# A change to a kernel

A Trainium2 kernel in raw Bass. Each change is traced through the code before it is run; then its result is given, and at the end why.

## The inputs

From the reference program:

~~~python
kernel_name = 'mk_vit_tower_d1_tok_img768_r4_e5d518'
~~~

The reference program's inputs, by name, type and shape:

~~~text
x: float32 [16, 2, 128, 128]
L0_tok_proj_w: float32 [192, 512]
L0_tok_proj_b: float32 [192]
L0_tok_pos_emb: float32 [1, 64, 192]
L0_attn_in_proj_w: float32 [768, 192]
L0_attn_conv_w: float32 [384, 1, 4]
L0_attn_conv_b: float32 [384]
L0_attn_x_proj_w: float32 [80, 384]
L0_attn_dt_proj_w: float32 [384, 48]
L0_attn_dt_proj_b: float32 [384]
L0_attn_A_log: float32 [384, 16]
L0_attn_D: float32 [384]
L0_attn_out_proj_w: float32 [192, 384]
L0_attn_alpha: float32 [384]
L0_attn_feature_gating: float32 [384]
L0_ffn_gate_w: float32 [8, 192]
L0_ffn_w1: float32 [8, 512, 192]
L0_ffn_w2: float32 [8, 192, 512]
L0_ffn_w3: float32 [8, 512, 192]
L0_ffn_ws1: float32 [512, 192]
L0_ffn_ws2: float32 [192, 512]
L0_ffn_ws3: float32 [512, 192]
~~~

## The kernel

This version passes the check below. Parts that the changes do not touch are left out, as marked.

~~~python
import numpy as np
import concourse.bass as bass
import concourse.mybir as mybir
from concourse.alu_op_type import AluOpType as ALU
from contextlib import ExitStack
F32 = mybir.dt.float32
F32R = mybir.dt.float32r
I32 = mybir.dt.int32
U32 = mybir.dt.uint32
ACT = mybir.ActivationFunctionType
AX = mybir.AxisListType
B, C_IN, IMG, PATCH = 16, 2, 128, 16
S = (IMG // PATCH) ** 2
D = 192
DA, DB = 128, D - 128
PD = C_IN * PATCH * PATCH
PK = PD // 128
T = B * S
TT = T // 128
G = 2
GT = T // G
GB = B // G
TPG = TT // G
I = 384
IC = I // 128
N = 16
# ... lines 27 to 29 left out
NB = N // NQ
PAIRS = TPG // 2
SLICES = NB * PAIRS
UNIT = 2 * NQ * 128
# ... lines 34 to 39 stand in the diff
HC = HID // 128
SLOT_TILES = (2 * T + E * 127) // 128
TILES = TT + SLOT_TILES
ROW = 2 * DA + 4
FIRST_EXPERT, WEIGHT, TOKEN = 2 * DA, 2 * DA + 1, 2 * DA + 3
# ... lines 45 to 47 left out
def program(nc, xT_d, projT_d, projb_d, pos_d, inT_d, par_d, xpT_d, dtT_d, outT_d, gateT_d, w13T_d, w2T_d, out_d):
    ctx = ExitStack()
    with ctx:
        def sb(name, shape, dt=F32):
            return ctx.enter_context(nc.sbuf_tensor(name, shape, dt))
        def sem(name):
            return ctx.enter_context(nc.semaphore(name))
        c_d = nc.dram_tensor("c_scratch", [G, NB, TPG, NQ, 128], F32).ap()
        rows_d = nc.dram_tensor("rows_scratch", [SLOT_TILES * 128, ROW], F32).ap()
        front_at = -(-nc.sbuf_base // 32) * 32
        sb("front_memory", [128, 3584])
        at = [front_at]
        def place(name, shape, dt=F32):
            size = -(-4 * int(np.prod(shape[1:])) // 32) * 32
            t = nc.alloc_sbuf_tensor_at(name, shape, dt, offset=at[0])
            at[0] += size
            return t
# ... lines 65 to 68 left out
        dtT = place("dtT", [R, I])
        posb = place("posb", [128, D])
# ... lines 71 to 77 stand in the diff
        sb("late_memory", [128, LATE])
        at[0] = late_at
        steps_and_inputs = place("dt_uT", [128, G, 2, IC, GT])
# ... lines 81 to 90 left out
        at[0] = late_at
        w13 = place("w13", [128, E + 1, 3, 2 * HID], F32R)
        assert at[0] == w13_end
        w13_raw = []
        for e in range(E + 1):
            at[0] = late_at + 4 * W13 * e + 4 * 2 * HID
# ... lines 97 to 103 stand in the diff
        te = place("te", [128, SLOT_TILES], I32)
        info = place("info", [128, SLOT_TILES, ROW - 2 * DA])
# ... lines 106 to 113 left out
        outT = sb("outT", [128, IC, D])
# ... lines 115 to 117 left out
        ones = sb("ones", [128, 128])
        before = sb("before", [128, 128])
        iota_i = sb("iota_i", [128, SLOT_TILES], I32)
# ... lines 121 to 126 stand in the diff
        mv = sb("mv", [128, TT, 2])
        veps = sb("veps", [128, TT])
        rstd = sb("rstd", [128, TT])
        xnT = sb("xnT", [128, 2, T])
# ... lines 131 to 138 stand in the diff
        ixf = place("ixf", [128, 2, TT])
        hot = place("hot", [128, 2, TT, E])
        mcum = place("mcum", [128, E, TT + 1])
# ... lines 142 to 153 left out
        sg = sb("sg", [128, G, IC, GT])
        msum = sb("msum", [128, E, TT + 1])
        same_expert = sb("same_expert", [128, E, TT + 1])
        token_i = sb("token_i", [128, TT + 1], I32)
        at[0] = sg_at
# ... lines 159 to 166 left out
        ps = ctx.enter_context(nc.psum_tensor("ps", [128, 8, 512], F32))
# ... lines 168 to 173 left out
        ld_w2s = sem("ld_w2s")
        raw_ld = [sem(f"raw_ld{v}") for v in range(2 * (E + 1))]
        high_ok = sem("high_ok")
        low_ok = sem("low_ok")
# ... lines 178 to 181 left out
        consts_ok = sem("consts_ok")
        patch_mm = sem("patch_mm")
        h0_ok = sem("h0_ok")
        aggr_ok = sem("aggr_ok")
        rstd_ok = sem("rstd_ok")
        xn_ok = sem("xn_ok")
        ends_ok = sem("ends_ok")
        xn_tr = sem("xn_tr")
        xnT_ok = sem("xnT_ok")
        in_mm = sem("in_mm")
        pads_ok = sem("pads_ok")
        hidden_ok = sem("hidden_ok")
# ... lines 194 to 217 left out
        dbu_mm = sem("dbu_mm")
        scan_ok = sem("scan_ok")
        cs_ok = sem("cs_ok")
        nsum_mm = sem("nsum_mm")
        yT_ok = sem("yT_ok")
        ysum_mm = sem("ysum_mm")
        y_ok = sem("y_ok")
        op_mm = sem("op_mm")
        h1_ok = sem("h1_ok")
        zero_ok = sem("zero_ok")
# ... lines 228 to 233 stand in the diff
        rank_mm = sem("rank_mm")
# ... lines 235 to 239 left out
        x_high_ok = sem("x_high_ok")
        x_low_ok = sem("x_low_ok")
        up_a = sem("up_a")
        up_c = sem("up_c")
        sa_ok = sem("sa_ok")
        hm_ok = sem("hm_ok")
# ... lines 246 to 252 left out
        token_ok = sem("token_ok")
# ... lines 254 to 261 stand in the diff
        def of_unit(n):
            return n // (IC * SLICES), n // SLICES % IC, n % SLICES
# ... lines 264 to 267 left out
        def yT(z):
# ... lines 269 to 317 stand in the diff
                    step(j * 2 + s, s % 2, False)
            for s in range(TILES - 2, TILES + 1):
                step(s, s % 2, True)
        @block.sync
        def _(sp):
            xT_v = xT_d.rearrange("(k p) t -> p k t", p=128)
            for t in range(TPG):
                sp.dma_start(xT[:, :, 128 * t:128 * (t + 1)], xT_v[:, :, 128 * t:128 * (t + 1)]).then_inc(ld_x[t], 16)
            sp.dma_start(xT[:, :, GT:T], xT_v[:, :, GT:T]).then_inc(ld_x[TPG], 16)
            def load_half(v):
                e, half = HALVES[v]
                if half == 0:
                    sp.dma_start(w13_raw[e][:, 0, :], w13T_d[e, 0:DA, :]).then_inc(raw_ld[v], 16)
                else:
                    for rows in (slice(0, DB), slice(DB, 128)):
                        sp.dma_start(w13_raw[e][rows, 1, :], w13T_d[e, DA:D, :]).then_inc(raw_ld[v], 16)
# ... lines 334 to 354 left out
            def load_w2(e):
                sp.dma_start(w2[:, e, :].rearrange("p (c d) -> p c d", c=HC),
                             w2T_d[e].rearrange("(c p) d -> p c d", p=128)).then_inc(ld_w2 if e else ld_w2s, 16)
            LAST = UNITS - SLICES
            sp.wait_ge(dbu_mm, IC * SLICES)
            sp.wait_ge(u_ok, G * IC)
            for v in range(IN_SCAN):
                load_half(v)
# ... lines 363 to 394 stand in the diff
            def store_shared(n):
                sp.wait_ge(ysb_ok, n + 1)
                sp.dma_start(sum_v[n], ysb[:, n % 2, :]).then_inc(y_st[n % 2], 16)
# ... lines 398 to 400 left out
            sp.wait_ge(scat_st, 16 * 2 * TT)
# ... lines 402 to 413 left out
            sp.wait_ge(sum_st, 16 * SLOT_TILES)
# ... lines 415 to 420 stand in the diff
            g, i, s = of_unit(n)
            pool.wait_ge(scan_ok, n + 1)
            if i == 0 and s % PAIRS == 0:
                pool.wait_ge(c_ld[s // PAIRS], 16 * (g + 1))
            pool.tensor_tensor(states[:, n % SLOTS, :], states[:, n % SLOTS, :], c_all[:, s, :],
                               ALU.mult).then_inc(cs_ok, 1)
        def inputs_of(eng, g, i):
            eng.wait_ge(dt_ok, IC * g + i + 1)
            end = dt[:, g, i, S - 1::S]
# ... lines 430 to 433 left out
        def _(pool):
            link = [0]
            def chain(ins):
                link[0] += 1
                ins.then_inc(pool_c, 1)
                pool.wait_ge(pool_c, link[0])
# ... lines 440 to 463 left out
            for n in range(UNITS):
# ... lines 465 to 467 left out
                if n in (36, 38):
                    pool.wait_ge(cs_ok, n + 1)
                    low_part(pool, (n - 36) // 2)
                    pool.wait_ge(low_ok, (n - 34) // 2)
# ... lines 472 to 484 stand in the diff
                    pool.indirect_dma_start(
                        out=rows_d, out_offset=bass.IndirectOffsetOnAxis(ap=pos_i[:, k, t:t + 1], axis=0),
                        in_=xn[:, t, :], in_offset=None).then_inc(scat_st, 16)
            def add_result(n, s, r):
                pool.tensor_copy(token_r[:, r:r + 1], token[:, n]).then_inc(token_ok, 1)
                pool.wait_ge(ysb_ok, s + 1)
                wait(pool, sum_st, s * 16 + 16 * -TT)
# ... lines 492 to 502 left out
                    add_result(bass.ds(j * 2 + n, 1), j * 2 + (n + TT), n % 2)
# ... lines 504 to 512 stand in the diff
        def _(act):
            link = [0]
            def chain(ins):
                link[0] += 1
                ins.then_inc(act_c, 1)
                act.wait_ge(act_c, link[0])
# ... lines 519 to 531 left out
            for z in range(0, SLOT_TILES, 4):
                end = min(z + 4, SLOT_TILES)
# ... lines 534 to 590 left out
            def y_transposed(z):
                act.wait_ge(nsum_mm, SLICES * (z + 1))
                if z >= 2:
                    act.wait_ge(ysum_mm, z - 1)
                act.activation(yT(z), summed_banks(z), ACT.Copy).then_inc(yT_ok, 1)
# ... lines 596 to 624 left out
            for k in range(4, G * IC * NB):
# ... lines 626 to 646 left out
                if k == 18:
                    act.wait_ge(dbu_mm, IC * SLICES)
                    for v in range(IN_SCAN):
                        high_part(act, v)
                if k == 18:
                    act.wait_ge(hidden_ok, 4 * IC)
                    act.activation(sg[:, 1, :, :], sg[:, 1, :, :], ACT.Silu).then_inc(hidden_ok, 1)
# ... lines 654 to 665 stand in the diff
                act.activation(xs_high[:, r, :, :], source, ACT.Copy).then_inc(x_high_ok, 1)
            def silu(s, r):
                act.wait_ge(up_a, s + 1)
                wait(act, hm_ok, s - 1)
                act.activation(sa[:, r, :], ps[:, r, :], ACT.Silu).then_inc(sa_ok, 1)
            def h_copy(s, r):
                act.wait_ge(hm_tr, s + 1)
# ... lines 673 to 688 stand in the diff
            link = [0]
            def chain(ins):
                link[0] += 1
                ins.then_inc(dve_c, 1)
                dve.wait_ge(dve_c, link[0])
# ... lines 694 to 696 left out
            def moments(g, added):
                tiles = range(TPG * g, TPG * (g + 1))
# ... lines 699 to 703 left out
            def summed_rows(g, add, added, last_norm=None):
                tiles = range(TPG * g, TPG * (g + 1))
                for t in tiles:
                    add(t)
                    if t > tiles[0]:
                        statistics(t - 1, added)
                    if last_norm and t == tiles[last_norm[1]]:
                        normed(last_norm[0])
                moments(g, added)
            def normed(n):
                dve.wait_ge(rstd_ok, n + 1)
                for t in range(TPG * (n % G), TPG * (n % G) + TPG):
                    dve.tensor_scalar(xn[:, t, 0:D], h0[:, t, :], mv[:, t, 0:1], rstd[:, t:t + 1],
                                      ALU.subtract, ALU.mult).then_inc(xn_ok, 1)
                if n >= G:
                    dve.wait_ge(xn_ok, TPG * (n + 1))
                    tiles = slice(TPG * (n % G), TPG * (n % G) + TPG)
                    dve.tensor_copy(xn[:, tiles, D:2 * DA], xn[:, tiles, DA:D]).then_inc(ends_ok, 1)
# ... lines 722 to 777 left out
            def scanned(n):
# ... lines 779 to 782 left out
                dve.tensor_tensor_scan(
                    states[:, n % SLOTS, :], decays[:, n // PAIRS % DBUF, n % PAIRS, :, :, :].rearrange("p q n s -> p (q n s)"),
                    unit_banks(n).rearrange("p b n -> p (b n)"), 0.0, ALU.mult, ALU.add).then_inc(scan_ok, 1)
            def gated_sum(z):
                g, i = z // IC, z % IC
                dve.wait_ge(ysum_mm, z + 1)
                dve.wait_ge(gate_ok, g + 1)
                dve.tensor_tensor(sg[:, g, i, :], ps[:, YBANK, :], sg[:, g, i, :], ALU.mult).then_inc(y_ok, 1)
# ... lines 791 to 796 stand in the diff
                if n in (2, 4):
# ... lines 798 to 800 left out
                if n == 8:
# ... lines 802 to 808 stand in the diff
                if n in (35, 37, 39):
# ... lines 810 to 838 stand in the diff
                    hot[:, :, :, :].rearrange("p k t e -> p (k t) e"),
                    iota[:, 0:E].unsqueeze(1).to_broadcast([128, 2 * TT, E]),
                    ixf[:, :, :].rearrange("p k t -> p (k t)").unsqueeze(2).to_broadcast([128, 2 * TT, E]),
                    ALU.is_equal))
                chain(dve.tensor_tensor(msum[:, :, 1:].rearrange("p e t -> p t e"), hot[:, 0, :, :], hot[:, 1, :, :],
                                        ALU.add))
                dve.tensor_tensor_scan(mcum[:, :, :].rearrange("p e t -> p (e t)"),
                                       same_expert[:, :, :].rearrange("p e t -> p (e t)"),
# ... lines 847 to 860 stand in the diff
                dve.tensor_copy(rank[:, :, :], ranks[:, :, 0:TT].rearrange("p e t -> p t e"))
                chain(dve.tensor_copy(cnt[:, :], ranks[:, :, TT]))
                gt_v = gt[:, :].rearrange("p (e k) -> p e k", k=TT)
                chain(dve.tensor_tensor(gt_v, cnt[:, :].unsqueeze(2).to_broadcast([128, E, TT]),
                                        steps[:, :].unsqueeze(1).to_broadcast([128, E, TT]), ALU.is_gt))
                chain(dve.tensor_reduce(ntile[:, :], gt_v, AX.X, ALU.add))
                chain(dve.tensor_tensor_scan(tend[:, :], ones[:, 0:E], ntile[:, :], 0.0, ALU.mult, ALU.add))
                chain(dve.tensor_tensor(base[:, :], tend[:, :], ntile[:, :], ALU.subtract))
            def slots():
                chain(dve.tensor_scalar(base[:, :], base[:, :], 128.0, None, ALU.mult))
                chain(dve.tensor_tensor(rank[:, :, :], rank[:, :, :],
                                        base[:, :].unsqueeze(1).to_broadcast([128, TT, E]), ALU.add))
                for k in range(2):
                    last = dve.tensor_tensor(hot[:, k, :, :], hot[:, k, :, :], rank[:, :, :], ALU.mult)
                chain(last)
                chain(dve.tensor_reduce(posf[:, :, :], hot[:, :, :, :], AX.X, ALU.add))
                dve.tensor_copy(pos_i[:, :, :], posf[:, :, :]).then_inc(pos_ok, 1)
            def tile_experts():
                chain(dve.tensor_tensor(tcmp[:, :, :], iota[:, :].unsqueeze(2).to_broadcast([128, SLOT_TILES, E]),
                                        tend[:, :].unsqueeze(1).to_broadcast([128, SLOT_TILES, E]), ALU.is_ge))
                chain(dve.tensor_reduce(tef[:, :], tcmp[:, :, :], AX.X, ALU.add))
                chain(dve.tensor_scalar(tef[:, :], tef[:, :], float(E - 1), None, ALU.min))
                dve.tensor_copy(te[:, :], tef[:, :]).then_inc(te_ok, 1)
            def slot_weights():
# ... lines 885 to 893 left out
                dve.tensor_tensor(weight[:, :], chosen[:, 0, :], chosen[:, 1, :], ALU.add).then_inc(slots_ok, 1)
                dve.wait_ge(slots_ok, 1)
                for r in range(2):
                    dve.wait_ge(y_st[r], 16 * TT // 2)
# ... lines 898 to 904 stand in the diff
                                  ALU.subtract).then_inc(x_low_ok, 1)
            def gated(s, r):
                dve.wait_ge(up_c, s + 1)
                dve.wait_ge(sa_ok, s + 1)
                dve.tensor_tensor(hm[:, r, :], ps[:, 2 + r, :], sa[:, r, :], ALU.mult).then_inc(hm_ok, 1)
            def result(s, r):
                dve.wait_ge(down_mm, s + 1)
                if isinstance(s, int) and s < TT:
                    wait(dve, y_st[r], 16 * (s // 2))
                    dve.tensor_tensor(ysb[:, r, :], ps[:, 6 + r, 0:D], h0[:, s, :], ALU.add).then_inc(ysb_ok, 1)
                    return
                if not isinstance(s, int) or s >= TT + 2:
                    dve.wait_ge(sum_st, s * 16 + -16 * (TT + 1))
                n = slice(s - TT, s - TT + 1) if isinstance(s, int) else bass.ds(s + -TT, 1)
# ... lines 919 to 931 stand in the diff
            def transposes(n):
                g = n % G
# ... lines 934 to 942 stand in the diff
                if n >= G:
                    pe.wait_ge(ends_ok, n - G + 1)
                for q in range(TPG):
                    last = pe.transpose(ps[0:end, banks[1], 128 * q:128 * (q + 1)], xn[:, TPG * g + q, DA:DA + end],
                                        ident[:, :])
                last.then_inc(xn_tr, 1)
# ... lines 949 to 978 left out
            def b_transposes(g):
                pe.wait_ge(ssm_ok, g + 1)
                rows = slice(ROW_B, ROW_B + N)
# ... lines 982 to 1048 left out
            def summed(n):
                z, s = n // SLICES, n % SLICES
                pe.wait_ge(cs_ok, n + 1)
                if s == 0:
                    if z >= 2:
                        pe.wait_ge(yT_ok, z - 1)
                    else:
                        pe.wait_ge(uT_ok, 1) if z == 0 else pe.wait_ge(hidden_ok, 2 * IC + 1)
                for q in range(2):
                    t = 2 * (s % PAIRS) + q
                    for c in range(NQ):
                        at_state = (q * NQ + c) * 128
                        last = pe.matmul(summed_banks(z)[:, 128 * t:128 * (t + 1)],
                                         states[:, n % SLOTS, at_state:at_state + 128], ident[:, :],
# ... lines 1063 to 1091 stand in the diff
                if n in (34, 36, 38, 40):
                    output((n - 34) // 2)
# ... lines 1094 to 1105 left out
                if n in (26, 28, 30):
                    if n == 26:
# ... lines 1108 to 1121 stand in the diff
            def x_transposes(s, r):
                if isinstance(s, int) and s < TT:
                    return
                pe.wait_ge(xs_ld[r], s * 8 + (16 - 8 * r - 8 * TT))
                pe.wait_ge(x_low_ok, s)
                pe.transpose(ps[:, 4, 0:128], xs[:, r, 0:DA], ident[:, :])
                pe.transpose(ps[:, 4, 128:256], xs[:, r, DA:], ident[:, :]).then_inc(xs_tr, 1)
            def expert(weights, s):
                if isinstance(s, int) and s < TT:
# ... lines 1131 to 1150 stand in the diff
                for c in range(HC):
                    last = pe.transpose(ps[:, 5, 128 * c:128 * (c + 1)], hm[:, r, 128 * c:128 * (c + 1)], ident[:, :])
                last.then_inc(hm_tr, 1)
# ... lines 1154 to 1161 stand in the diff
                for c in range(HC):
# ... lines 1163 to 1193 stand in the diff
           L0_attn_x_proj_w, L0_attn_dt_proj_w, L0_attn_dt_proj_b, L0_attn_A_log, L0_attn_D, L0_attn_out_proj_w,
# ... lines 1195 to 1229 left out
~~~

## The check

Each version is built for the chip and then run in the instruction-level simulator with its race detector on. The run must end, and the outputs must be finite and agree with the reference within bounds. A version can fail by a data race, a semaphore race, a deadlock, NaN or inf, wrong values, a read of memory that it has not written, or a refusal by the build. The simulator fills memory that was never written with NaN and refuses most reads of bytes that still belong to an earlier tile.

## Change 1, to the kernel above

~~~diff
--- before.py
+++ after.py
@@ -34,6 +34,7 @@
 UNITS = G * IC * SLICES
 ROW_B, ROW_C, XP = 64, 96, 112
 SLOTS, DBUF = 4, 3
+STAGED = 3
 POOL_SLICES = 5
 E = 8
 HID = 512
@@ -71,7 +72,9 @@
         projb = place("projb", [128, D])
         assert at[0] <= front_at + 4 * 3584
         at[0] = front_at
-        ends_high = place("ends_high", [128, 2, 2 * HID], F32R)
+        ends_high = place("ends_high", [128, STAGED, 2 * HID], F32R)
+        xs_high = place("xs_high", [128, 2, 2, 128], F32R)
+        assert at[0] <= front_at + 4 * 3584
         W13 = 3 * 2 * HID
         LATE = 37376
         late_at = -(-nc.sbuf_base // 32) * 32
@@ -97,7 +100,6 @@
             w13_raw.append(place(f"w13_raw{e}", [128, 2, 2 * HID]))
         w2 = place("w2", [128, E + 1, HC * D])
         xs = place("xs", [128, 2, 2 * DA])
-        xs_high = place("xs_high", [128, 2, 2, 128], F32R)
         xs_low = place("xs_low", [128, 2, 2, 128], F32R)
         ysb = place("ysb", [128, 2, D])
         tef = place("tef", [128, SLOT_TILES])
@@ -121,6 +123,7 @@
         iota = sb("iota", [128, SLOT_TILES])
         steps = sb("steps", [128, TT])
         neghalf = sb("neghalf", [128, TPG])
+        negmean = sb("negmean", [128, TPG])
         h0 = sb("h0", [128, TT, D])
         xn = sb("xn", [128, TT, ROW])
         stats = sb("stats", [128, TT, 6])
@@ -131,8 +134,8 @@
         ssm_at = -(-nc.sbuf_base // 32) * 32
         ssm = sb("ssm", [XP, G, GT])
         at[0] = ssm_at
-        lg = place("lg", [128, TT, E])
-        sc = place("sc", [128, TT, E])
+        lg = place("lg", [128, TT, E + 2])
+        sc = place("sc", [128, TT, E + 2])
         red = place("red", [128, 4, TT])
         m8 = place("m8", [128, TT, 8])
         ix = place("ix", [128, TT, 8], U32)
@@ -228,6 +231,8 @@
         zero_st = sem("zero_st")
         ids_ok = sem("ids_ok")
         lg_mm = sem("lg_mm")
+        lg_ok = sem("lg_ok")
+        top_ok = sem("top_ok")
         lmax_ok = sem("lmax_ok")
         lexp_ok = sem("lexp_ok")
         mcum_ok = sem("mcum_ok")
@@ -254,8 +259,10 @@
         add_start = sem("add_start")
         spare_st = sem("spare_st")
         sum_st = sem("sum_st")
+        def pair_bank(p):
+            return ps[:, 2 * p + 1, 0:2 * D].rearrange("p (q d) -> p q d", q=2)
         def with_output_bank(t):
-            return ps[:, YBANK if t > TPG and t % 2 else FBANK, 0:D]
+            return ps[:, FBANK, 0:D] if t < TPG else pair_bank((t - TPG) // 2)[:, t % 2, :]
         ORDER = [(0, 0), (0, 1), (0, 2), (1, 0), (1, 1), (1, 2), (0, 3), (0, 4), (0, 5), (1, 3), (1, 4), (1, 5)]
         PROJ_BANK = [4, 5, 6, 7, 4, 5, 5, 6, 7, 7, 7, 7]
         YBANK, FBANK = 6, 7
@@ -269,49 +276,53 @@
             return xnT[:, z % 2, GT * (z // IC):GT * (z // IC + 1)]
         rows_v = rows_d.rearrange("(s p) d -> s p d", p=128)
         sum_v = out_d.rearrange("(s p) d -> s p d", p=128)
-        HALVES = [(0, 0), (0, 1), (1, 0), (2, 0), (2, 1), (3, 0), (3, 1), (1, 1)] + [
-            (e, half) for e in range(4, E + 1) for half in range(2)]
-        IN_SCAN, BY_POOL = 2, 10
+        HALVES = [(0, 0), (0, 1), (8, 0), (1, 0), (2, 0), (2, 1), (3, 0), (3, 1), (4, 1), (1, 1), (4, 0), (5, 0),
+                  (5, 1), (6, 0), (6, 1), (7, 0), (7, 1), (8, 1)]
+        IN_SCAN, BY_POOL = 2, 5
         ENDS = [v for v in range(len(HALVES)) if HALVES[v][1]]
         def converted_at(s):
-            first = IN_SCAN + 2 * (s + 1)
-            return range(first, min(first + 2, len(HALVES))) if s >= -1 else range(0)
+            first = CONVERTED + 2 * (s - FIRST_STEP)
+            return range(first, min(first + 2, len(HALVES)))
         def low_at(s):
-            first = BY_POOL + 2 * (s - 3)
-            return range(first, min(first + 2, len(HALVES))) if s >= 3 else range(0)
+            first = BY_POOL + 1 + 2 * (s - FIRST_STEP)
+            return range(first, min(first + 2, len(HALVES)))
         def high_part(act, v):
             e, half = HALVES[v]
             act.wait_ge(raw_ld[v], 16 * (1 + half))
             if half == 0:
                 act.activation(w13[:, e, 0, :], w13_raw[e][:, 0, :], ACT.Copy).then_inc(high_ok, 1)
                 return
-            slot = ENDS.index(v) % 2
-            if ENDS.index(v) >= 2:
-                act.wait_ge(low_ok, ENDS[ENDS.index(v) - 2] + 1)
+            slot = ENDS.index(v) % STAGED
+            if ENDS.index(v) >= STAGED:
+                act.wait_ge(low_ok, ENDS[ENDS.index(v) - STAGED] + 1)
             act.activation(ends_high[DB:, slot, :], w13_raw[e][DB:, 1, :], ACT.Copy)
             act.activation(w13[0:DB, e, 2, :], w13_raw[e][0:DB, 1, :], ACT.Copy).then_inc(high_ok, 1)
         def low_part(eng, v):
             e, half = HALVES[v]
             eng.wait_ge(high_ok, v + 1)
             wait(eng, low_ok, v)
-            rows, high = (slice(DB, 128), ends_high[DB:, ENDS.index(v) % 2, :].bitcast(F32)) if half else (
+            rows, high = (slice(DB, 128), ends_high[DB:, ENDS.index(v) % STAGED, :].bitcast(F32)) if half else (
                 slice(0, 128), w13[:, e, 0, :].bitcast(F32))
             eng.tensor_tensor(w13[rows, e, 1 + half, :], w13_raw[e][rows, half, :], high,
                               ALU.subtract).then_inc(low_ok, 1)
         def wait(eng, signal, count):
             if not isinstance(count, int) or count > 0:
                 eng.wait_ge(signal, count)
+        def early_x(s):
+            if s < 2:
+                return ps[:, YBANK:FBANK + 1, 128 * s:128 * (s + 1)]
+            return xnT[:, :, 128 * s:128 * (s + 1)]
         block = ctx.enter_context(nc.Block())
+        FIRST_STEP, CONVERTED = 2, 10
         LOOP_START = TT + 5
         assert (TILES - 2 - LOOP_START) % 2 == 0
-        def stage_loop(eng, parts, between=None):
+        def stage_loop(eng, parts, between):
             def step(s, r, ends):
                 for lag, part in parts:
                     if not ends or 0 <= s + lag < TILES:
                         part(s + lag, (r + lag) % 2)
-            for s in range(-2, LOOP_START):
-                if between:
-                    between(s)
+            for s in range(FIRST_STEP, LOOP_START):
+                between(s)
                 step(s, s % 2, True)
             with eng.Fori(0, (TILES - 2 - LOOP_START) // 2) as j:
                 for s in range(LOOP_START, LOOP_START + 2):
@@ -363,32 +374,41 @@
             sp.wait_ge(ysum_mm, IC)
             for e in range(2):
                 load_w2(e)
+            sp.wait_ge(ysum_mm, IC + 1)
+            load_half(2)
             sp.wait_ge(decay_ok, G * IC * NB)
             sp.wait_ge(dbu_mm, LAST)
-            load_half(2)
+            load_half(3)
             sp.wait_ge(cs_ok, LAST + 1)
             load_w2(2)
-            for v in (3, 4):
-                sp.wait_ge(dbu_mm, LAST + v - 1)
+            for v in (4, 5):
+                sp.wait_ge(dbu_mm, LAST + v - 2)
                 load_half(v)
             sp.wait_ge(cs_ok, LAST + 3)
             load_w2(3)
             load_w2(4)
-            for v in (5, 6):
-                sp.wait_ge(dbu_mm, LAST + v)
+            sp.wait_ge(dbu_mm, LAST + 5)
+            load_half(6)
+            sp.wait_ge(dbu_mm, LAST + 6)
+            load_half(7)
+            sp.wait_ge(scan_ok, UNITS - 4)
+            load_half(8)
+            sp.wait_ge(dbu_mm, UNITS)
+            sp.wait_ge(scan_ok, UNITS - 2)
+            for v in range(9, 13):
                 load_half(v)
+            sp.wait_ge(scan_ok, UNITS)
+            load_half(13)
+            sp.wait_ge(nsum_mm, UNITS - 3)
+            load_half(14)
+            sp.wait_ge(nsum_mm, UNITS)
+            for v in (15, 16):
+                load_half(v)
+            sp.wait_ge(ysum_mm, G * IC)
+            load_half(17)
             sp.wait_ge(cs_ok, UNITS - 2)
             for e in range(5, E + 1):
                 load_w2(e)
-            sp.wait_ge(cs_ok, UNITS)
-            for v in range(7, 12):
-                load_half(v)
-            sp.wait_ge(nsum_mm, UNITS)
-            for v in range(12, 16):
-                load_half(v)
-            sp.wait_ge(ysum_mm, G * IC)
-            for v in range(16, len(HALVES)):
-                load_half(v)
             def load_rows(n, r):
                 wait(sp, xs_tr, n - 1)
                 sp.dma_start(xs[:, r, :], rows_v[n][:, 0:2 * DA]).then_inc(xs_ld[r], 16)
@@ -415,6 +435,8 @@
         def inverse_deviation(pool, chain, n):
             pool.wait_ge(aggr_ok, n + 1)
             sl = slice(TPG * (n % G), TPG * (n % G) + TPG)
+            if n == G:
+                pool.tensor_scalar(negmean[:, :], mv[:, sl, 0], -1.0, None, ALU.mult)
             chain(pool.tensor_scalar(veps[:, sl], mv[:, sl, 1], EPS, 1.0, ALU.add, ALU.mult))
             pool.tensor_tensor(rstd[:, sl], veps[:, sl], neghalf[:, :], ALU.pow).then_inc(rstd_ok, 1)
         def weighted(pool, n):
@@ -472,13 +494,10 @@
                 if n == 42:
                     inverse_deviation(pool, chain, G)
             pool.wait_ge(cs_ok, UNITS)
-            for v in range(IN_SCAN, IN_SCAN + 3):
-                low_part(pool, v)
-            pool.wait_ge(low_ok, IN_SCAN + 3)
-            inverse_deviation(pool, chain, G + 1)
-            for v in range(IN_SCAN + 3, BY_POOL):
+            for v in range(IN_SCAN, BY_POOL):
                 low_part(pool, v)
             pool.wait_ge(low_ok, BY_POOL)
+            inverse_deviation(pool, chain, G + 1)
             pool.wait_ge(pos_ok, 1)
             for t in range(TT):
                 for k in range(2):
@@ -504,9 +523,10 @@
         def transposed_to_sbuf(act, n):
             g = n % G
             act.wait_ge(xn_tr, n + 1)
-            banks, end = ((2, 3), DB) if n < G else ((FBANK, 4), 128)
+            banks, end = ((2, 3), DB) if n < G else ((4 if n > G else YBANK, FBANK), 128)
             act.activation(xnT[:, 0, g * GT:(g + 1) * GT], ps[:, banks[0], :], ACT.Copy).then_inc(xnT_ok, 1)
-            act.activation(xnT[0:end, 1, g * GT:(g + 1) * GT], ps[0:end, banks[1], :], ACT.Copy).then_inc(xnT_ok, 1)
+            if n <= G:
+                act.activation(xnT[0:end, 1, g * GT:(g + 1) * GT], ps[0:end, banks[1], :], ACT.Copy).then_inc(xnT_ok, 1)
             if n >= G:
                 act.wait_ge(xnT_ok, 2 * (n + 1))
         @block.scalar
@@ -654,12 +674,22 @@
                     gate_ends(1)
                 if k % NB == NB - 1 and k >= 2 * NB - 1:
                     y_transposed(k // NB - 1)
+            high_part(act, 2)
+            act.wait_ge(rstd_ok, G + 1)
+            for t in range(TPG):
+                last = act.activation(xn[:, t, 0:D], h0[:, t, :], ACT.Identity, bias=negmean[:, t:t + 1])
+            chain(last)
+            for t in range(TPG):
+                last = act.activation(xn[:, t, 0:D], xn[:, t, 0:D], ACT.Copy, scale=rstd[:, t:t + 1]).then_inc(xn_ok, 1)
+            act.wait_ge(xn_ok, TPG * (G + 1))
+            act.activation(xn[:, 0:TPG, D:2 * DA], xn[:, 0:TPG, DA:D], ACT.Copy).then_inc(ends_ok, 1)
+            for v in (3, 4):
+                high_part(act, v)
             transposed_to_sbuf(act, G)
-            act.wait_ge(cs_ok, UNITS - 1)
             def x_high(s, r):
                 wait(act, up_c, s - 1)
                 if isinstance(s, int) and s < TT:
-                    source = xnT[:, :, 128 * s:128 * (s + 1)]
+                    source = early_x(s)
                 else:
                     act.wait_ge(xs_tr, s + (1 - TT))
                     source = ps[:, 4, 0:256].rearrange("p (k n) -> p k n", k=2)
@@ -673,16 +703,29 @@
                 act.activation(hT[:, r, :, :], ps[:, 5, :].rearrange("p (c n) -> p c n", c=HC),
                                ACT.Copy).then_inc(hT_ok, 1)
             def between(s):
-                if s == 0:
-                    act.wait_ge(dbu_mm, UNITS)
-                    y_transposed(G * IC - 1)
-                if s == 1:
-                    transposed_to_sbuf(act, G + 1)
-                if s == 2:
-                    act.wait_ge(lmax_ok, 1)
-                    act.activation(sc[:, :, :], lg[:, :, :], ACT.Exp).then_inc(lexp_ok, 1)
                 for v in converted_at(s):
                     high_part(act, v)
+            x_high(0, 0)
+            x_high(1, 1)
+            act.preload_act_table_set("silu_and_others")
+            for v in (5, 6):
+                high_part(act, v)
+            act.wait_ge(dbu_mm, UNITS)
+            y_transposed(G * IC - 1)
+            high_part(act, 7)
+            silu(0, 0)
+            high_part(act, 8)
+            x_high(2, 0)
+            silu(1, 1)
+            high_part(act, 9)
+            h_copy(0, 0)
+            transposed_to_sbuf(act, G + 1)
+            x_high(3, 1)
+            act.preload_act_table_set("natural_log_exp_and_others")
+            act.wait_ge(lmax_ok, 1)
+            act.activation(sc[:, :, :], lg[:, :, :], ACT.Exp).then_inc(lexp_ok, 1)
+            silu(2, 0)
+            h_copy(1, 1)
             stage_loop(act, [(1, silu), (2, x_high), (0, h_copy)], between)
         @block.vector
         def _(dve):
@@ -791,6 +834,10 @@
             def with_output(t):
                 dve.wait_ge(op_mm, t + 1)
                 dve.tensor_tensor(h0[:, t, :], with_output_bank(t), h0[:, t, :], ALU.add).then_inc(h1_ok, 1)
+            def pair_with_output(p):
+                dve.wait_ge(op_mm, TPG + p + 1)
+                tiles = slice(TPG + 2 * p, TPG + 2 * p + 2)
+                dve.tensor_tensor(h0[:, tiles, :], pair_bank(p), h0[:, tiles, :], ALU.add).then_inc(h1_ok, 1)
             time_step(0, 0)
             for n in range(UNITS):
                 scanned(n)
@@ -802,7 +849,7 @@
                     b_columns(1)
                 if n in (16, 17, 18):
                     time_step(1, n - 16)
-                if n % SLICES == SLICES - 2 and n >= SLICES:
+                if n >= SLICES and n % SLICES == (SLICES // 2 if n > UNITS - SLICES else SLICES - 2):
                     gated_sum(n // SLICES - 1)
                 if n in (34, 36, 38, 40):
                     with_output((n - 34) // 2)
@@ -810,29 +857,35 @@
                     statistics((n - 35) // 2, h1_ok)
                 if n == 41:
                     moments(0, h1_ok)
-                if n == 45:
-                    normed(G)
-            def over_e(ap):
-                return ap.unsqueeze(2).to_broadcast([128, TT, E])
             def second_rows():
-                gated_sum(G * IC - 1)
-                summed_rows(1, with_output, h1_ok)
+                for p in range(2):
+                    pair_with_output(p)
+                for t in range(TPG, TT):
+                    dve.wait_ge(h1_ok, TPG + (t - TPG) // 2 + 1)
+                    last = dve.bn_stats(stats[:, t, :], h0[:, t, :])
+                chain(last)
+                for t in range(TPG, TT):
+                    last = dve.bn_aggr(mv[:, t, :], stats[:, t, :])
+                last.then_inc(aggr_ok, 1)
+            def read_logits(g):
+                dve.wait_ge(lg_mm, g + 1)
+                tiles = slice(TPG * g, TPG * (g + 1))
+                dve.tensor_copy(lg[:, tiles, 0:E], ps[:, 4, 0:TPG * E].rearrange("p (t e) -> p t e", t=TPG)
+                                ).then_inc(lg_ok, 1)
+            def largest(g):
+                dve.wait_ge(lg_ok, g + 1)
+                for t in range(TPG * g, TPG * (g + 1)):
+                    last = dve.max(m8[:, t, :], lg[:, t, 0:E])
+                last.then_inc(top_ok, 1)
+            def largest_at(g):
+                dve.wait_ge(top_ok, g + 1)
+                for t in range(TPG * g, TPG * (g + 1)):
+                    last = dve.max_index(ix[:, t, :], m8[:, t, :], lg[:, t, 0:E])
+                chain(last)
             def shifted_logits():
-                dve.wait_ge(lg_mm, G)
-                chain(dve.tensor_copy(lg[:, :, :], ps[:, 4, 0:TT * E].rearrange("p (t e) -> p t e", t=TT)))
-                chain(dve.tensor_reduce(red[:, 0, :], lg[:, :, :], AX.X, ALU.max))
-                dve.tensor_tensor(lg[:, :, :], lg[:, :, :], over_e(red[:, 0, :]), ALU.subtract).then_inc(lmax_ok, 1)
-            def top_two():
-                dve.wait_ge(lexp_ok, 1)
-                chain(dve.tensor_reduce(red[:, 1, :], sc[:, :, :], AX.X, ALU.add))
-                chain(dve.reciprocal(red[:, 1, :], red[:, 1, :]))
-                chain(dve.tensor_tensor(sc[:, :, :], sc[:, :, :], over_e(red[:, 1, :]), ALU.mult))
-                for t in range(TT):
-                    last = dve.max(m8[:, t, :], sc[:, t, :])
-                chain(last)
-                for t in range(TT):
-                    last = dve.max_index(ix[:, t, :], m8[:, t, :], sc[:, t, :])
-                chain(last)
+                chain(dve.tensor_copy(lg[:, :, E:E + 2], m8[:, :, 0:2]))
+                dve.tensor_tensor(lg[:, :, :], lg[:, :, :], m8[:, :, 0:1].to_broadcast([128, TT, E + 2]),
+                                  ALU.subtract).then_inc(lmax_ok, 1)
             def one_hots():
                 chain(dve.tensor_copy(ixf[:, :, :], ix[:, :, 0:2].rearrange("p t k -> p k t")))
                 chain(dve.tensor_tensor(
@@ -847,14 +900,18 @@
                                        msum[:, :, :].rearrange("p e t -> p (e t)"), 0.0,
                                        ALU.mult, ALU.add).then_inc(mcum_ok, 1)
             def token_weights():
-                chain(dve.tensor_tensor(red[:, 2, :], m8[:, :, 0], m8[:, :, 1], ALU.add))
+                dve.wait_ge(lexp_ok, 1)
+                chain(dve.tensor_reduce(red[:, 1, :], sc[:, :, 0:E], AX.X, ALU.add))
+                chain(dve.reciprocal(red[:, 1, :], red[:, 1, :]))
+                chain(dve.tensor_tensor(sc[:, :, E:E + 2], sc[:, :, E:E + 2],
+                                        red[:, 1, :].unsqueeze(2).to_broadcast([128, TT, 2]), ALU.mult))
+                chain(dve.tensor_tensor(red[:, 2, :], sc[:, :, E], sc[:, :, E + 1], ALU.add))
                 chain(dve.tensor_scalar(red[:, 2, :], red[:, 2, :], 1e-20, None, ALU.add))
                 chain(dve.reciprocal(red[:, 2, :], red[:, 2, :]))
                 dve.wait_ge(ids_ok, 1)
                 dve.tensor_copy(xn[:, :, FIRST_EXPERT], ixf[:, 0, :])
-                for k in range(2):
-                    last = dve.tensor_tensor(xn[:, :, WEIGHT + k], m8[:, :, k], red[:, 2, :], ALU.mult)
-                chain(last)
+                chain(dve.tensor_tensor(xn[:, :, WEIGHT:WEIGHT + 2], sc[:, :, E:E + 2],
+                                        red[:, 2, :].unsqueeze(2).to_broadcast([128, TT, 2]), ALU.mult))
             def tile_counts():
                 dve.wait_ge(rank_mm, 1)
                 ranks = ps[:, 4, 0:E * (TT + 1)].rearrange("p (e t) -> p e t", e=E)
@@ -898,7 +955,7 @@
             def x_low(s, r):
                 dve.wait_ge(x_high_ok, s + 1)
                 if isinstance(s, int) and s < TT:
-                    source = xnT[:, :, 128 * s:128 * (s + 1)]
+                    source = early_x(s)
                 else:
                     source = ps[:, 4, 0:256].rearrange("p (k n) -> p k n", k=2)
                 dve.tensor_tensor(xs_low[:, r, :, :], source, xs_high[:, r, :, :].bitcast(F32),
@@ -919,13 +976,39 @@
                 dve.tensor_tensor(ysb[:, r, :], ps[:, 6 + r, 0:D], weight[:, n].to_broadcast([128, D]),
                                   ALU.mult).then_inc(ysb_ok, 1)
             def between(s):
-                for stage in {0: (second_rows,), 2: (shifted_logits, top_two), 3: (one_hots, token_weights),
-                              4: (tile_counts, slots), 5: (tile_experts,), TT + 1: (slot_weights,)}.get(s, ()):
-                    stage()
-                if s == 1:
-                    normed(G + 1)
+                if s == FIRST_STEP + 1:
+                    tile_experts()
+                if s == TT + 1:
+                    slot_weights()
                 for v in low_at(s):
                     low_part(dve, v)
+            read_logits(0)
+            dve.wait_ge(cs_ok, UNITS - 1)
+            x_low(0, 0)
+            x_low(1, 1)
+            largest(0)
+            largest_at(0)
+            gated_sum(G * IC - 1)
+            second_rows()
+            gated(0, 0)
+            x_low(2, 0)
+            normed(G + 1)
+            dve.wait_ge(xn_tr, G + 2)
+            dve.tensor_copy(xnT[:, 1, GT:T], ps[:, FBANK, :]).then_inc(xnT_ok, 1)
+            gated(1, 1)
+            low_part(dve, BY_POOL)
+            read_logits(1)
+            largest(1)
+            dve.wait_ge(top_ok, G)
+            largest_at(1)
+            shifted_logits()
+            one_hots()
+            token_weights()
+            tile_counts()
+            slots()
+            x_low(3, 1)
+            result(0, 0)
+            gated(2, 0)
             stage_loop(dve, [(1, gated), (2, x_low), (-1, result)], between)
         @block.tensor
         def _(pe):
@@ -934,9 +1017,13 @@
                 if n < G:
                     banks, end = (2, 3), DB
                 else:
-                    banks, end = (FBANK, 4), 128
+                    banks, end = (4 if n > G else YBANK, FBANK), 128
                 if n == 1:
                     pe.wait_ge(xnT_ok, 2)
+                if n == G:
+                    pe.wait_ge(y_ok, G * IC - 1)
+                if n == G + 1:
+                    pe.wait_ge(lg_ok, 1)
                 for q in range(TPG):
                     pe.wait_ge(xn_ok, TPG * n + q + 1)
                     pe.transpose(ps[:, banks[0], 128 * q:128 * (q + 1)], xn[:, TPG * g + q, 0:DA], ident[:, :])
@@ -1063,29 +1150,41 @@
                                          start=(s == 0 and q == 0 and c == 0), stop=True, is_transpose=True,
                                          skip_group_check=True)
                 last.then_inc(nsum_mm, 1)
-            def skip_and_sum(z):
+            def skip(z):
                 g, i = z // IC, z % IC
                 if z:
                     pe.wait_ge(y_ok, z)
                 else:
                     pe.wait_ge(hidden_ok, 2 * IC + 2)
+                if z == G * IC - 1:
+                    pe.wait_ge(x_low_ok, 2)
                 pe.matmul(ps[:, YBANK, :], diagD[:, i, :], hid[g][:, i, :], start=True, stop=True)
+            def sum_after_skip(z):
                 pe.wait_ge(yT_ok, z + 1)
                 for q in range(TPG):
                     last = pe.matmul(ps[:, YBANK, 128 * q:128 * (q + 1)], yT(z)[:, 128 * q:128 * (q + 1)], ident[:, :],
                                      start=False, stop=True, is_transpose=True, skip_group_check=True)
                 last.then_inc(ysum_mm, 1)
             def output(t):
-                g, q = t // TPG, t % TPG
-                if q == 0:
-                    pe.wait_ge(y_ok, IC * (g + 1))
-                    pe.wait_ge(xnT_ok, 2 * (G + 1)) if g else pe.wait_ge(hidden_ok, 4 * IC)
-                if g == 0 and t or g and q >= 2:
-                    pe.wait_ge(h1_ok, t - g)
+                if t == 0:
+                    pe.wait_ge(y_ok, IC)
+                    pe.wait_ge(hidden_ok, 4 * IC)
+                else:
+                    pe.wait_ge(h1_ok, t)
                 for i in range(IC):
-                    last = pe.matmul(with_output_bank(t), sg[:, g, i, 128 * q:128 * (q + 1)], outT[:, i, :],
+                    last = pe.matmul(with_output_bank(t), sg[:, 0, i, 128 * t:128 * (t + 1)], outT[:, i, :],
                                      start=(i == 0), stop=(i == IC - 1))
                 last.then_inc(op_mm, 1)
+            def pair_output(p, chunks):
+                pe.wait_ge(y_ok, IC + chunks[-1] + 1)
+                pe.wait_ge(scan_ok, UNITS - 1 + p)
+                for q in range(2):
+                    t = 2 * p + q
+                    for i in chunks:
+                        last = pe.matmul(with_output_bank(TPG + t), sg[:, 1, i, 128 * t:128 * (t + 1)], outT[:, i, :],
+                                         start=(i == 0), stop=True, skip_group_check=True)
+                if chunks[-1] == IC - 1:
+                    last.then_inc(op_mm, 1)
             LAG = SLOTS - 1
             for n in range(UNITS):
                 inputs(n)
@@ -1108,14 +1207,12 @@
                         pe.wait_ge(uT_ok, IC * G)
                     project(3 * IC + (n - 26) // 2)
                 if n >= SLICES + LAG and n % SLICES == LAG + 1:
-                    skip_and_sum(n // SLICES - 1)
-            transposes(G)
-            for n in range(UNITS - LAG, UNITS - 1):
-                summed(n)
+                    skip(n // SLICES - 1)
+                    sum_after_skip(n // SLICES - 1)
             def logits(g):
-                pe.wait_ge(xnT_ok, 2 * (G + G))
+                pe.wait_ge(xnT_ok, 2 * (G + g + 1))
                 for t in range(TPG * g, TPG * (g + 1)):
-                    o = ps[:, 4, t * E:(t + 1) * E]
+                    o = ps[:, 4, (t - TPG * g) * E:(t - TPG * g + 1) * E]
                     pe.matmul(o, xnT[:, 0, 128 * t:128 * (t + 1)], gateTa[:, :], start=True, stop=False)
                     last = pe.matmul(o, xnT[0:DB, 1, 128 * t:128 * (t + 1)], gateTb[:, :], start=False, stop=True)
                 last.then_inc(lg_mm, 1)
@@ -1131,20 +1228,26 @@
                     return weights[:, 0]
                 n = slice(s - TT, s - TT + 1) if isinstance(s, int) else bass.ds(s + -TT, 1)
                 return weights[:, 1:E + 1][:, pe.value_load(te[0:1, n], min_val=0, max_val=E - 1)]
+            def up_half(s, r, we, c):
+                high, low = xs_high[:, r, :, :], xs_low[:, r, :, :]
+                o = ps[:, 2 * c + r, :]
+                wh, wl, ends = (we[:, k, c * HID:(c + 1) * HID] for k in range(3))
+                pe.matmul(o, high[:, 0, :], wh, start=True, stop=False)
+                pe.matmul(o, high[:, 0, :], wl, start=False, stop=False)
+                pe.matmul(o, low[:, 0, :], wh, start=False, stop=False)
+                pe.matmul(o, low[:, 0, :], wl, start=False, stop=False)
+                pe.matmul(o, high[:, 1, :], ends, start=False, stop=False)
+                return pe.matmul(o, low[:, 1, :], ends, start=False, stop=True)
+            def up_first(s, r, we):
+                pe.wait_ge(x_low_ok, s + 1)
+                wait(pe, hm_ok, s - 1)
+                up_half(s, r, we, 0).then_inc(up_a, 1)
+            def up_second(s, r, we):
+                up_half(s, r, we, 1).then_inc(up_c, 1)
             def up(s, r):
                 we = expert(w13, s)
-                pe.wait_ge(x_low_ok, s + 1)
-                wait(pe, hm_ok, s - 1)
-                high, low = xs_high[:, r, :, :], xs_low[:, r, :, :]
-                for c, done in ((0, up_a), (1, up_c)):
-                    o = ps[:, 2 * c + r, :]
-                    wh, wl, ends = (we[:, k, c * HID:(c + 1) * HID] for k in range(3))
-                    pe.matmul(o, high[:, 0, :], wh, start=True, stop=False)
-                    pe.matmul(o, high[:, 0, :], wl, start=False, stop=False)
-                    pe.matmul(o, low[:, 0, :], wh, start=False, stop=False)
-                    pe.matmul(o, low[:, 0, :], wl, start=False, stop=False)
-                    pe.matmul(o, high[:, 1, :], ends, start=False, stop=False)
-                    pe.matmul(o, low[:, 1, :], ends, start=False, stop=True).then_inc(done, 1)
+                up_first(s, r, we)
+                up_second(s, r, we)
             def h_transposes(s, r):
                 pe.wait_ge(hm_ok, s + 1)
                 wait(pe, hT_ok, s)
@@ -1154,8 +1257,6 @@
             def down(s, r):
                 we = expert(w2, s)
                 pe.wait_ge(hT_ok, s + 1)
-                if isinstance(s, int) and s == 0:
-                    pe.wait_ge(h1_ok, TT)
                 if isinstance(s, int) and s == 1:
                     pe.wait_ge(xnT_ok, 2 * (G + 2))
                 wait(pe, ysb_ok, s - 1)
@@ -1163,31 +1264,44 @@
                     last = pe.matmul(ps[:, 6 + r, 0:D], hT[:, r, c, :], we[:, c * D:(c + 1) * D],
                                      start=(c == 0), stop=(c == HC - 1))
                 last.then_inc(down_mm, 1)
+            def ranks():
+                pe.wait_ge(mcum_ok, 1)
+                pe.wait_ge(consts_ok, 3)
+                o = ps[:, 4, 0:E * (TT + 1)]
+                pe.matmul(o, ones[:, :], mcum[:, :, :].rearrange("p e t -> p (e t)"), start=True, stop=True)
+                pe.matmul(o.rearrange("p (e t) -> p e t", e=E)[:, :, 0:TT], before[:, :], msum[:, :, 1:],
+                          start=False, stop=True, skip_group_check=True).then_inc(rank_mm, 1)
             def between(s):
-                if s == -1:
-                    pe.wait_ge(ld_w2s, 16)
-                    pe.wait_ge(low_ok, 2)
-                if s == 0:
-                    summed(UNITS - 1)
-                    skip_and_sum(G * IC - 1)
-                    for t in range(TPG, TT):
-                        output(t)
-                if s == 1:
-                    transposes(G + 1)
-                if s == 2:
-                    logits(0)
-                    logits(1)
-                if s == 4:
-                    pe.wait_ge(mcum_ok, 1)
-                    pe.wait_ge(consts_ok, 3)
-                    o = ps[:, 4, 0:E * (TT + 1)]
-                    pe.matmul(o, ones[:, :], mcum[:, :, :].rearrange("p e t -> p (e t)"), start=True, stop=True)
-                    pe.matmul(o.rearrange("p (e t) -> p e t", e=E)[:, :, 0:TT], before[:, :], msum[:, :, 1:],
-                              start=False, stop=True, skip_group_check=True).then_inc(rank_mm, 1)
                 if s == TT - 1:
                     pe.wait_ge(te_ok, 1)
                     pe.wait_ge(ld_w2, 16 * E)
                     pe.wait_ge(low_ok, len(HALVES))
+            shared = w13[:, 0]
+            transposes(G)
+            summed(UNITS - 3)
+            logits(0)
+            pair_output(0, range(IC - 1))
+            summed(UNITS - 2)
+            pair_output(1, range(IC - 1))
+            skip(G * IC - 1)
+            summed(UNITS - 1)
+            sum_after_skip(G * IC - 1)
+            pe.wait_ge(ld_w2s, 16)
+            pe.wait_ge(low_ok, IN_SCAN)
+            up_first(0, 0, shared)
+            for p in range(2):
+                pair_output(p, range(IC - 1, IC))
+            up_second(0, 0, shared)
+            pe.wait_ge(h1_ok, TPG + 2)
+            up(1, 1)
+            h_transposes(0, 0)
+            transposes(G + 1)
+            down(0, 0)
+            logits(1)
+            up_first(2, 0, shared)
+            h_transposes(1, 1)
+            ranks()
+            up_second(2, 0, shared)
             stage_loop(pe, [(1, up), (2, x_transposes), (0, h_transposes), (-1, down)], between)
 _ARRAYS = ("xT", "projT", "projb", "pos", "inT", "params", "xpT", "dtT", "outT", "gateT", "w13T", "w2T")
 def kernel(x, L0_tok_proj_w, L0_tok_proj_b, L0_tok_pos_emb, L0_attn_in_proj_w, L0_attn_conv_w, L0_attn_conv_b,
~~~

### Trace

1. The diff, in order.
 - Constants: `STAGED = 3`. `ends_high` gets three slots; `xs_high` moves to front memory beside it.
 - `negmean` is added. `lg` and `sc` widen to `E + 2`. Semaphores `lg_ok` and `top_ok` are added.
 - `pair_bank(p)` is bank `2p + 1` holding two 192-column halves; `with_output_bank` uses it for t >= TPG.
 - `HALVES` is reordered; `BY_POOL = 5`; `early_x` reads banks 6 and 7 for s < 2; the loop starts at `FIRST_STEP = 2`.
 - Sync: weight-half loads move earlier. Pool: `negmean`, fewer low parts.
 - Scalar: norms group 0, banks of `transposed_to_sbuf` change, a hand-ordered prologue replaces early `between` steps.
 - Vector: `pair_with_output`, `second_rows`, logits read in two groups, top-two taken from logits, a prologue.
 - Tensor: `skip`/`sum_after_skip`, `pair_output`, `up_half`, `ranks`, a prologue.

2. Does the front memory hold? Per partition, `ends_high` is 3 × 1024 = 3072 words and `xs_high` is 2 × 2 × 128 = 512 words. The sum is 3584, exactly the bound in `assert at[0] <= front_at + 4 * 3584`.

3. Does staging three slots work? `ENDS` is [1, 5, 7, 8, 9, ...]. Half 5 takes slot 1 and half 7 slot 2. Half 8 takes slot 0 and waits `low_ok` 2; half 9 takes slot 1 and waits `low_ok` 6, which is half 5's subtraction. The Vector queue issues `low_part(dve, BY_POOL)` with BY_POOL = 5 after `gated(1, 1)`, which needs `silu(1, 1)`; the Scalar queue issues that before `high_part(act, 9)`. No cycle there.

4. Is group 0's norm ordered? Pool writes `negmean` after `aggr_ok` 3, ahead of the `rstd_ok` increment; Scalar waits `rstd_ok` 3. The Identity pass is chained before the Copy pass, and the four Copy passes bring `xn_ok` to 12, which `transposes(G)` reaches at q = 3. `ends_ok` 1 is raised by the Scalar copy and awaited by the PE. All the bytes have a writer.

5. Counts in the prologue. `h1_ok` gets 4 from `with_output` and 2 from pairs, matching `pe.wait_ge(h1_ok, TPG + 2)`. `op_mm` reaches 5 and 6, matching `TPG + p + 1`. `xnT_ok` for n = 3 gets one increment from Scalar and one from Vector, total 8, matching `2 * (G + 2)` in `down(1, 1)`. `logits(0)` waits 6, which group 0's two copies complete. `y_ok` 5 comes from `gated_sum(4)`, now at n = 44, after the PE's `sum_after_skip(4)` at n = 44.

6. Deadlock on the long chain? PE `transposes(G + 1)` needs `normed(G + 1)`, which needs Pool's `inverse_deviation(G + 1)`, which needs low parts 2 to 4. Their high parts come before Scalar's `transposed_to_sbuf(act, G)`. Vector reaches `normed` after `gated(0, 0)` and `x_low(2, 0)`; `x_high(2, 0)` follows `silu(0, 0)` and half 8, whose load waits `scan_ok` 44. The chain advances.

7. Banks 6 and 7. `early_x` data must survive until both x passes finish: `skip(5)` waits `x_low_ok` 2 before writing bank 6, and `transposes(G + 1)` writes bank 7 later on the same queue. Scalar's `x_high(1, 1)` may read banks 6 and 7 while Vector's `x_low(0, 0)`, released by `x_high_ok` 1, reads them too. The Trainium skill's PSUM page says reads against reads on a bank and quadrant also collide on silicon. `dve.wait_ge(cs_ok, UNITS - 1)` does not order the two. No value is overwritten, and whether the race detector counts two reads is not printed; this remains a possible fault.

8. Banks 1 and 3 for pairs. `pair_output` waits `scan_ok` 47 for p = 0 and 48 for p = 1, so the scans 46 and 47 have been read (the definition of `unit_banks` is left out). `up(1, 1)` writes banks 1 and 3 only after `h1_ok` 6. `up_first(0)` and `up_second(0)` use banks 0 and 2. The reuse order is sound.

9. Does the split accumulation inside one pair bank hold? The matmul is `start=(i == 0), stop=True, skip_group_check=True`, called first with chunks [0, 1] and later with [2]. By hand for p = 0, bank 1:
 - q = 0, i = 0: `start` true; the bank's bits clear, columns 0–191 are written and their bits set.
 - q = 0, i = 1: adds into columns 0–191.
 - q = 1, i = 0: `start` true again in the same bank, all 128 partitions. The PSUM page states that such a first matmul clears the written-bits of the whole 2 KiB bank on the quadrants it writes. Columns 0–191 keep data but lose their bits; columns 192–383 are set.
 - q = 1, i = 1: adds into 192–383.
 - Second call, i = 2, q = 0: `start` false, columns 0–191 have clear bits, so the product overwrites the sum of chunks 0 and 1.
 - i = 2, q = 1: bits set, adds correctly.

10. Could anything restore those bits? Between the calls the PE runs the other pair (bank 3), `skip`, `summed`, `sum_after_skip` and `up_first` (bank 0). None of the printed bank choices sets columns 0–191 of bank 1. Could the clear be narrower in this simulator? The kernel itself relies on bank-wide clearing: `summed` sets `start=(s == 0 and q == 0 and c == 0)` once and lets other columns' first writes find clear bits. The checker follows written-bits, and `skip_group_check=True` takes the group check away.

11. The consequence. For p = 0 and p = 1, tiles 4 and 6 get only chunk 2 of the three-chunk output projection. `pair_with_output` adds that to `h0`, so the residual, norm, logits, routing and result of 256 tokens are off. The values are finite. The old `output` ran all three chunks per tile without interleaving a second start, so the fault is new.

12. Remaining places. `lg` columns 8 and 9 are written by the copy from `m8` before the subtraction reads them. `token_weights` waits `lexp_ok` before `sc`. `read_logits(1)` reads bank 4 after `logits(1)`, whose wait `xnT_ok` 8 covers Scalar's read of bank 4. `ranks` waits `mcum_ok`.

13. Weighing. The lost partial sums in tiles 4 and 6 occur on every schedule, while the overlapping reads of step 7 are only possible and may not be flagged. The forecast is a run that ends with finite but wrong outputs.

Verdict before the run: it gives wrong values (chance of passing: 5 in 100).

### Result

The version failed with a data race.

~~~text
PsumBankConflict: PSUM bank conflict (core 0): DVE READ(ps) and the earlier Activation READ(ps) both use PSUM bank 6, partitions 0-31, and nothing orders them: the earlier instruction is Activation instruction #281 and engine DVE is only synchronized with Activation instructions through #280.
Prior Instruction I-957 : ACT Activation out=[dt.float32r@xs_high_57_set+256:[[512, 128], [1, 256]]] in=[dt.float32@ps_set+3200:[[4096, 128], [512, 2], [1, 128]], 0, 1, 0] func=ActivationFunctionType.Copy  update:S[x_high_ok]++1
Current Instruction I-1525 : DVE TensorTensor wait:S[x_high_ok]>=1 out=[dt.float32r@xs_low_78_set:[[512, 128], [1, 256]]] in=[dt.float32@ps_set+3072:[[4096, 128], [512, 2], [1, 128]], dt.float32@xs_high_57_set:[[512, 128], [1, 256]]] op=AluOpType.subtract  update:S[x_low_ok]++1
~~~

## Trying a fix

Step 7 found this: the Activation READ, I-957, is `x_high(1, 1)`, and the DVE READ, I-1525, is `x_low(0, 0)`, released by `x_high_ok` 1 though it needs 2. The patch supplies that wait. It also mends the lost sums of step 9.

~~~diff
--- before.py
+++ after.py
@@ -985,4 +985,5 @@
             read_logits(0)
             dve.wait_ge(cs_ok, UNITS - 1)
+            dve.wait_ge(x_high_ok, 2)
             x_low(0, 0)
             x_low(1, 1)
@@ -1183,5 +1184,5 @@
                     for i in chunks:
                         last = pe.matmul(with_output_bank(TPG + t), sg[:, 1, i, 128 * t:128 * (t + 1)], outT[:, i, :],
-                                         start=(i == 0), stop=True, skip_group_check=True)
+                                         start=(i == 0 and q == 0), stop=True, skip_group_check=True)
                 if chunks[-1] == IC - 1:
                     last.then_inc(op_mm, 1)
~~~

Vector now starts its reads of banks 6 and 7 after both early Scalar reads; Scalar reaches the second without needing Vector's result, so no cycle arises. With one start per pair bank, the q = 1 columns find clear bits and overwrite, and the q = 0 columns keep theirs, so chunk 2 adds to both. The remaining risk is another fault behind the first, above all the earlier weight loads into memory whose layout is left out. Chance of passing: 80 in 100.

The patched version passed the check.

The run confirms that the patched version passes in the simulator; it was not run on a chip. The new wait cures the bank conflict: both early Scalar reads end before the Vector reads start. It gives up the overlap of `x_low(0, 0)` with `x_high(1, 1)`, the very overlap at fault. The new `start` condition was not tested alone, so the pass does not prove that hunk.

## Why change 1 failed

The deciding rule comes from the message and the Trainium skill's PSUM page: two engines may not use one bank and quadrant at once, reads against reads included. In the earlier kernel both passes read `xnT` in SBUF for these tiles, so no bank was shared. By that page overlapping reads would harm a chip too: it measured collision errors and wrong data for this pairing.

The trace in hindsight. Step 7 found the exact pair and that nothing orders it, then shelved it: "whether the race detector counts two reads is not printed". The check lists a race detector, and the PSUM page the step cited says reads against reads collide. "No value is overwritten" was no defence, because colliding reads themselves return wrong data on that page.

Step 13 then ranked the pair as only "possible". The absence of an order is fixed by the code, and a race found while running comes before any comparison of outputs, so it should have ranked first. The forecast of a run that ends with wrong outputs was therefore false.

The second fault, in step 9, stands on the printed code. `start=(i == 0)` clears the bank's bits again at q = 1, so the later chunk overwrites the first tile's sum. It likely would have given wrong values, but no run shows it alone. The patched version does not have it: its second hunk makes this `start=(i == 0 and q == 0)`.

To carry over. When a change moves an operand from SBUF to PSUM and two engines use it in a pipeline, check every pair of accesses by different engines to one bank and quadrant, reads against reads included, also where they belong to different tiles. A semaphore that orders each tile with itself does not order tile s + 1 on one engine with tile s on the other.
